# A change to a kernel

A Trainium2 kernel in raw Bass. Each change is traced through the code before it is run; then its result is given, and at the end why.

## The kernel

This version passes the check below. Parts that the changes do not touch are left out, as marked.

~~~python
from contextlib import ExitStack
import numpy as np
import concourse.bass as bass
# ... lines 4 to 9 stand in the diff
P = 128
SEQ = 64
TILES = 16
HEADS, HD = 16, 64
PAIRS = HEADS // 2
DEPTH = 6
WINDOW = 32
# ... lines 17 to 22 left out
def build(nc, a, out):
    ctx = ExitStack()
    with ctx:
        def sb(name, shape, dt=F32):
            return ctx.enter_context(nc.sbuf_tensor(name, shape, dt))
# ... lines 28 to 30 left out
        primed = []
        def sem(name, first=0):
            s = ctx.enter_context(nc.semaphore(name))
            if first:
                primed.append((s, first))
            return s
        k.x = sb("x_all", [P, TILES, P])
        k.y = sb("y_all", [P, TILES, P])
        k.ident = sb("ident", [P, P])
        k.shift = sb("shift", [P, P])
        k.ones = sb("ones", [1, P])
        k.onescol = sb("onescol", [P, 1])
        k.power = sb("power", [P, HEADS])
# ... lines 44 to 50 left out
        k.qT = sb("qT", [P, 2, PAIRS, P])
        k.kT = sb("kT", [P, 2, PAIRS, P])
        k.v2 = sb("v2", [P, 2, 2, 512])
        k.logit = sb("logit", [P, 2, HEADS, SEQ])
        k.prob = sb("prob", [P, 2, HEADS, SEQ])
        k.probT = sb("probT", [P, PAIRS, P])
        k.oT = sb("oT", [P, PAIRS, P])
        k.top = sb("top", [P, 2, HEADS])
        k.den = sb("den", [P, 2, HEADS])
        k.rden = sb("rden", [P, 2, HEADS])
        k.w0 = pb("w0", [P, 1024])
        k.w1 = pb("w1", [P, 1024])
        k.w2 = pb("w2", [P, 1024])
        k.pt = pb("pt", [P, 512])
        k.py = pb("py", [P, 512])
# ... lines 66 to 69 left out
        k.a_ty = k.a_ty.rearrange("p (h n) -> p h n", h=PAIRS)
        k.a_lo = sb("a_lo", [P, PAIRS])
        k.a_to0 = sb("a_to0", [P, PAIRS])
        k.a_to1 = sb("a_to1", [1, P])
        k.a_mask = sb("a_mask", [P, SEQ])
        k.b_wqkv = sb("b_wqkv", [P, 3072])
        k.b_wo = sb("b_wo", [P, PAIRS, P])
        k.b_scales = sb("b_scales", [P, 4 * HD])
        k.rope = sb("rope", [P, 4 * HD])
        k.rot = sb("rot", [P, 4, HD])
        k.band = sb("band", [P, SEQ])
        k.ytile = sb("ytile", [P, 2, P])
# ... lines 82 to 90 stand in the diff
        k.c_b2 = sb("c_b2", [1, P])
        k.xs = sb("xs", [P, 2, 4, P])
        k.xnT = sb("xnT", [P, 2, 512])
        k.gate = sb("gate", [P, 3, 512])
        k.hid = sb("hid", [P, 3, 512])
        k.stats4 = sb("stats4", [P, TILES, 6])
# ... lines 97 to 103 left out
        k.s_v = sb("s_v", [P, 2, 2, PAIRS, 2, 8])
        k.s_rows = sb("s_rows", [P, P])
        k.s_oT = sb("s_oT", [P, P])
        k.wmax = sb("wmax", [P, 4])
        k.wmaxT = sb("wmaxT", [4, 1])
        k.wdiag = sb("wdiag", [4, 4])
# ... lines 110 to 115 stand in the diff
        k.f_ws = sb("f_ws", [P, 1])
        k.f_bias = sb("f_bias", [P, P])
        k.f_scale = sb("f_scale", [P, TILES])
        k.f_rscale = sb("f_rscale", [P, TILES])
        k.m_proj = sb("m_proj", [P, 9, 4, P])
        k.m_bfc = sb("m_bfc", [P, 9, 4])
# ... lines 122 to 129 left out
        k.m_tri = sb("m_tri", [P, SEQ])
# ... lines 131 to 137 left out
        k.s_k8 = wide(k.straight).rearrange("p (s j n) -> p s j n", s=2, j=8)
        k.m_scaled = wide(k.xs).rearrange("p (s j n) -> p s j n", s=2, j=4)
        k.f_int, k.f_mag = (wide(k.sq)[:, i * P:(i + 1) * P].bitcast(mybir.dt.int32) for i in range(2))
        k.f_val, k.f_low = (wide(k.sq)[:, i * P:(i + 1) * P] for i in range(2, 4))
        k.f_q, k.f_qT = (k.prob[:, i, :, :].rearrange("p h n -> p (h n)").bitcast(BF16)
                         .rearrange("p (t n) -> p t n", n=P) for i in range(2))
        k.m_xT = k.qT[:, :, :, :].rearrange("p a h n -> p (a h n)").rearrange("p (q n) -> p q n", q=4)
        k.m_projT = k.kT[:, :, :, :].rearrange("p a h n -> p (a h n)")
        k.m_sq = k.logit[:, :, :, :].rearrange("p a h n -> p (a h n)")
        k.m_greater = k.sq[:, 0, :, :].rearrange("p h n -> p (h n)").rearrange("p (t m) -> p t m", t=TILES)
        k.m_equal = k.sq[:, 1, :, :].rearrange("p h n -> p (h n)").rearrange("p (t m) -> p t m", t=TILES)
        k.m_gateT = k.v2[0:9, :, :, :].rearrange("p a b n -> p (a b n)")
        k.m_hid = [b[:, :, :, :].rearrange("p a h n -> p (a h n)").rearrange("p (c n) -> p c n", c=4)
                   for b in (k.straight, k.turned)]
        k.loaded = sem("loaded")
        k.stored = sem("stored")
        k.consts = sem("consts")
        k.powers = sem("powers")
        k.primed = sem("primed")
        k.xT_psum = sem("xT_psum", PHANTOM)
        k.xT_ready = sem("xT_ready", PHANTOM)
        k.q_psum = sem("q_psum", PHANTOM)
        k.k_psum = sem("k_psum", PHANTOM)
        k.v_psum = sem("v_psum", PHANTOM)
        k.qT_ready = sem("qT_ready", PHANTOM)
        k.kT_ready = sem("kT_ready", PHANTOM)
        k.v_ready = sem("v_ready", PHANTOM)
        k.s_psum = sem("s_psum", PHANTOM)
        k.masked = sem("masked", PHANTOM)
        k.top_ready = sem("top_ready", PHANTOM)
        k.shifted = sem("shifted", PHANTOM)
# ... lines 169 to 171 left out
        k.prob_ready = sem("prob_ready", PHANTOM)
        k.pT_psum = sem("pT_psum", PHANTOM)
        k.pT_ready = sem("pT_ready", PHANTOM)
        k.o_psum = sem("o_psum", PHANTOM)
        k.oT_ready = sem("oT_ready", PHANTOM)
        k.y_psum = sem("y_psum", PHANTOM)
        k.updated = sem("updated", PHANTOM)
        k.ctx_loaded = [sem("ctx_even"), sem("ctx_odd")]
        k.norm = Names()
        k.norm.stat = sem("norm_stat", PHANTOM)
        k.norm.mv = sem("norm_mv", PHANTOM)
        k.norm.eps = sem("norm_eps", PHANTOM)
        k.norm.rstd = sem("norm_rstd", PHANTOM)
        k.norm.normed = sem("norm_normed", PHANTOM)
# ... lines 186 to 189 left out
        k.all_normed = sem("all_normed")
        B = PHANTOM + TILES
        k.b_loaded = sem("b_loaded")
        k.rot_ready = sem("rot_ready")
        k.y_copied = sem("y_copied", B)
        k.half_shifted = sem("half_shifted", B)
        k.q_squared = sem("q_squared", B)
        k.k_squared = sem("k_squared", B)
        k.q_turned = sem("q_turned", B)
# ... lines 199 to 208 stand in the diff
        k.k_final = sem("k_final", B)
        k.qT_psum = sem("qT_psum", B)
        k.kT_psum = sem("kT_psum", B)
        k.c_loaded = sem("c_loaded")
        k.sh_psum = sem("sh_psum", PHANTOM)
        k.xs_low = sem("xs_low", PHANTOM)
# ... lines 215 to 226 left out
        k.y_done = sem("y_done", PHANTOM)
        k.d = Names()
        k.d.xT_psum = sem("small_xT_psum", PHANTOM)
        k.d.xT_ready = sem("small_xT_ready", PHANTOM)
        k.d.q_psum = sem("small_q_psum", PHANTOM)
        k.d.k_psum = sem("small_k_psum", PHANTOM)
        k.d.v_psum = sem("small_v_psum", PHANTOM)
        k.d.q_ready = sem("small_q_ready", PHANTOM)
        k.d.k8_ready = sem("small_k8_ready", PHANTOM)
        k.d.v_ready = sem("small_v_ready", PHANTOM)
        k.d.s_psum = sem("small_s_psum", PHANTOM)
        k.d.top = sem("small_top", PHANTOM)
        k.d.shifted = sem("small_shifted", PHANTOM)
# ... lines 240 to 242 left out
        k.d.pT_psum = sem("small_pT_psum", PHANTOM)
        k.d.pT_ready = sem("small_pT_ready", PHANTOM)
        k.d.o_psum = sem("small_o_psum", PHANTOM)
        k.d.rows = sem("small_rows", PHANTOM)
        k.d.o_turned = sem("small_o_turned", PHANTOM)
        k.d.oT_ready = sem("small_oT_ready", PHANTOM)
        k.d.y_psum = sem("small_y_psum", PHANTOM)
        k.d.updated = sem("small_updated", PHANTOM)
        k.quant = Names()
        k.quant.wmax = sem("quant_wmax")
        k.quant.turned = sem("quant_turned")
        k.quant.diag = sem("quant_diag")
        k.quant.spread = sem("quant_spread")
        k.quant.done = sem("quant_done")
# ... lines 257 to 259 left out
        k.f.turned = sem("fp8_turned")
        k.f.qT = sem("fp8_qT")
        k.f.product = sem("fp8_product")
        k.f.done = sem("fp8_done")
        k.e = []
        for n in (2, 3):
# ... lines 266 to 268 left out
            e.turned = sem(f"experts{n}_turned")
# ... lines 270 to 276 left out
            e.done = sem(f"experts{n}_done")
# ... lines 278 to 287 left out
        e.norm2 = sem("experts3_norm2")
        e.floor = sem("experts3_floor")
        e.rnorm = sem("experts3_rnorm")
# ... lines 291 to 293 left out
        out_psum, scaled, added = (sem("experts_" + name, PHANTOM) for name in ("out_psum", "scaled", "added"))
# ... lines 295 to 300 left out
        def _(sp):
            sync_program(nc, sp, k, a, out)
        @block.tensor
        def _(pe):
            tensor_program(nc, pe, k)
        @block.scalar
        def _(act):
            scalar_program(nc, act, k)
        @block.vector
        def _(dve):
            vector_program(nc, dve, k)
        @block.gpsimd
        def _(pool):
# ... lines 314 to 316 left out
def steps(eng, first, step):
    with eng.Fori(1, TILES - 2, 2) as t:
        step(first + t, 1, t)
        step(first + t + 1, 0, t + 1)
    step(first + (TILES - 1), 1, TILES - 1)
def tile(ap, t):
    return ap[:, t, :] if isinstance(t, int) else ap[:, bass.ds(t, 1), :].rearrange("p a n -> p (a n)")
def cross0_tensor(pe, k, first):
    def front(T, s):
# ... lines 326 to 346 left out
    def step(T, s, t):
        front(T, s)
        attend_tail_tensor(pe, k, T - 1, 1 - s, k.a_ty, k.a_to1, k.qT_ready)
        wait_apart(pe, k, k.qT_ready, T + 1)
        pe.wait_ge(k.kT_ready, T + 1)
        scores_tensor(pe, k, s)
# ... lines 353 to 358 left out
def wait_apart(eng, k, s, value):
    if not isinstance(value, int):
        eng.to_reg(value)
    eng.wait_ge(k.consts, 5)
    eng.wait_ge(s, value)
# ... lines 364 to 367 left out
def scores_tensor(pe, k, s):
    for h in range(PAIRS):
        for p in range(2):
            for b in range(2):
                r = slice(64 * p, 64 * p + 64)
                c = slice(64 * b, 64 * b + 64)
                mm = pe.matmul(k.w1[c, 512 * p + 64 * h:512 * p + 64 * h + 64], k.qT[r, s, h, c],
                               k.kT[r, s, h, c], start=True, stop=True)
    mm.then_inc(k.s_psum, 1)
def attend_tail_tensor(pe, k, T, s, w_out, b_out, w0_free, ahead=1):
# ... lines 378 to 380 left out
        mm = pe.transpose(k.w2[:, h * P:(h + 1) * P], k.prob[:, s, 2 * h:2 * h + 2, :].rearrange("p a m -> p (a m)"), k.ident[:, :])
# ... lines 382 to 395 left out
        mm = pe.matmul(k.py[:, 0:P], k.oT[:, h, :], w_out[:, h, :],
                       start=(h == 0), stop=(b_out is None and h == PAIRS - 1))
    if b_out is not None:
        mm = pe.matmul(k.py[:, 0:P], k.ones[0:1, :], b_out[0:1, :], start=False, stop=True)
    mm.then_inc(k.y_psum, 1)
def cross0_scalar(act, k, first):
    def front(T, s):
        act.wait_ge(k.xT_psum, T + 1)
        act.copy(k.xT[:, s, :], k.pt[:, 0:P]).then_inc(k.xT_ready, 1)
    def fill(T, s):
        act.wait_ge(k.k_psum, T + 1)
        act.copy(k.kT[:, s, :, :], k.w1[:, :]).then_inc(k.kT_ready, 1)
        act.wait_ge(k.v_psum, T + 1)
        act.copy(k.v2[:, s, :, :], k.w2[:, :]).then_inc(k.v_ready, 1)
    def step(T, s, t):
        front(T, s)
        exp_scalar(act, k, T - 1, 1 - s, 0.125)
        fill(T, s)
        probT_scalar(act, k, T - 1)
# ... lines 415 to 419 left out
def exp_scalar(act, k, T, s, scale):
    act.wait_ge(k.shifted, T + 1)
    act.activation(k.prob[:, s, :, :], k.logit[:, s, :, :], ACT.Exp, scale=scale).then_inc(k.exp_ready, 1)
def probT_scalar(act, k, T):
    act.wait_ge(k.pT_psum, T + 1)
    act.wait_ge(k.o_psum, T)
    act.copy(k.probT[:, :, :], k.w2[:, :]).then_inc(k.pT_ready, 1)
def softmax_shift_vector(dve, k, T, s, mask):
    dve.wait_ge(k.s_psum, T + 1)
    flat = k.logit[:, s, :, :]
    dve.tensor_tensor(flat.rearrange("p (h a) m -> p a h m", a=2),
                      k.w1[:, :].rearrange("p (a h m) -> p a h m", a=2, m=SEQ),
                      mask[:, None, None, :].broadcast_to([P, 2, PAIRS, SEQ]), ALU.add).then_inc(k.masked, 1)
    dve.wait_ge(k.masked, T + 1)
    dve.tensor_reduce(k.top[:, s, :], flat, AX.X, ALU.max).then_inc(k.top_ready, 1)
    dve.wait_ge(k.top_ready, T + 1)
    dve.tensor_tensor(flat, flat, k.top[:, s, :, None].broadcast_to([P, HEADS, SEQ]),
                      ALU.subtract).then_inc(k.shifted, 1)
def softmax_sum_vector(dve, k, T, s):
    dve.wait_ge(k.exp_ready, T + 1)
    dve.tensor_reduce(k.den[:, s, :], k.prob[:, s, :, :], AX.X,
                      ALU.add).then_inc(k.den_ready, 1)
    dve.wait_ge(k.den_ready, T + 1)
    dve.reciprocal(k.rden[:, s, :], k.den[:, s, :]).then_inc(k.rden_ready, 1)
def softmax_scale_gpsimd(pool, k, T, s):
    pool.wait_ge(k.rden_ready, T + 1)
    flat = k.prob[:, s, :, :]
    pool.tensor_tensor(flat, flat, k.rden[:, s, :, None].broadcast_to([P, HEADS, SEQ]),
                       ALU.mult).then_inc(k.prob_ready, 1)
# ... lines 449 to 455 left out
def rstd_gpsimd(pool, k, n, T, s):
    pool.wait_ge(n.mv, T + 1)
    pool.tensor_tensor(k.rstd[:, s, :], k.mv[:, s, 1:2], k.eps[:, 0:1], ALU.add).then_inc(n.eps, 1)
    pool.wait_ge(n.eps, T + 1)
    pool.tensor_tensor(k.rstd[:, s, :], k.rstd[:, s, :], k.power[:, 0:1], ALU.pow).then_inc(n.rstd, 1)
def cross0_vector(dve, k, first):
    def norm(T, s, t):
        rows = tile(k.x, t)
        stats_vector(dve, k, k.norm, T, s, rows)
        dve.wait_ge(k.xT_psum, T - 1)
        normalise_vector(dve, k, k.norm, T, s, rows, k.normed[:, s, :]).then_inc(k.norm.normed, 1)
    def q_bias(T, s):
        dve.wait_ge(k.q_psum, T + 1)
        dve.tensor_tensor(k.qT[:, s, :, :], k.w0[:, :].rearrange("p (h n) -> p h n", n=P),
                          k.a_lo[:, :, None].broadcast_to([P, PAIRS, P]), ALU.add).then_inc(k.qT_ready, 1)
    def tail(T, t):
        dve.wait_ge(k.o_psum, T + 1)
        dve.wait_ge(k.y_psum, T)
        dve.tensor_tensor(k.oT[:, :, :], k.w0[:, :].rearrange("p (h n) -> p h n", n=P),
                          k.a_to0[:, :, None].broadcast_to([P, PAIRS, P]), ALU.add).then_inc(k.oT_ready, 1)
        dve.wait_ge(k.y_psum, T + 1)
        dve.tensor_tensor(tile(k.x, t), tile(k.x, t), k.py[:, 0:P], ALU.add).then_inc(k.updated, 1)
    def step(T, s, t):
        norm(T, s, t)
        softmax_shift_vector(dve, k, T - 1, 1 - s, k.a_mask)
        q_bias(T, s)
        softmax_sum_vector(dve, k, T - 1, 1 - s)
        tail(T - 1, t - 1)
# ... lines 484 to 486 left out
    last = first + TILES - 1
# ... lines 488 to 490 left out
def cross0_gpsimd(pool, k, first):
    def step(T, s, t):
        rstd_gpsimd(pool, k, k.norm, T, s)
        softmax_scale_gpsimd(pool, k, T - 1, 1 - s)
    rstd_gpsimd(pool, k, k.norm, first, 0)
    steps(pool, first, step)
    softmax_scale_gpsimd(pool, k, first + TILES - 1, 1)
def fresh_vector(dve, k, n):
    with dve.Fori(0, TILES) as t:
# ... lines 500 to 505 left out
    for t in range(TILES):
        last = dve.tensor_scalar(k.y[:, t, :], k.x[:, t, :], k.mv4[:, t, 0:1], k.rstd4[:, t:t + 1],
                                 ALU.subtract, ALU.mult)
    last.then_inc(k.all_normed, 1)
def fresh_gpsimd(pool, k, n):
    pool.wait_ge(k.all_mv, n)
    pool.tensor_tensor(k.rstd4[:, :], k.mv4[:, :, 1], k.eps[:, 0:1].broadcast_to([P, TILES]),
                       ALU.add).then_inc(k.all_eps, 1)
# ... lines 514 to 676 stand in the diff
        pe.wait_ge(k.xnT_ready, Q)
        pe.matmul(k.pt[:, 0:256].rearrange("p (j d) -> p j d", j=4), k.shift[:, :], k.y[:, 4 * q:4 * q + 4, 64:P],
                  start=True, stop=True).then_inc(k.sh_psum, 1)
        pe.wait_ge(k.quad_normed, Q + 1)
        pe.wait_ge(k.xs_high, Q + 1)
        for j in range(4):
            mm = pe.transpose(k.pt[:, j * P:(j + 1) * P], k.xs[:, s, j, :], k.ident[:, :])
        mm.then_inc(k.quad_turned, 1)
    def hidden(Q, s):
        pe.wait_ge(k.xnT_ready, Q + 1)
        for c, (at, n) in enumerate(CHUNKS):
            w = (k.w0, k.w1, k.w2)[c]
# ... lines 689 to 692 left out
    def output(Q):
        pe.wait_ge(k.y_done, Q)
# ... lines 695 to 702 left out
    pe.wait_ge(k.updated, first + TILES)
# ... lines 704 to 709 left out
def gated_scalar(act, k, first, qfirst):
    def front(Q, q, s):
        act.wait_ge(k.quad_turned, Q - 1)
        act.copy(k.xs[:, s, :, 0:64], k.y[:, 4 * q:4 * q + 4, 0:64]).then_inc(k.xs_low, 1)
        act.wait_ge(k.sh_psum, Q + 1)
        act.copy(k.xs[:, s, :, 64:P], k.pt[:, 0:256].rearrange("p (j d) -> p j d", j=4)).then_inc(k.xs_high, 1)
# ... lines 716 to 721 left out
    act.wait_ge(k.updated, first + TILES)
# ... lines 723 to 728 left out
def gated_vector(dve, k, first, qfirst):
    def front(Q, q, s):
        dve.wait_ge(k.xs_low, Q + 1)
        dve.wait_ge(k.xs_high, Q + 1)
        for j in range(4):
            last = dve.bn_stats(k.stats4[:, 4 * s + j, :], k.xs[:, s, j, :])
        last.then_inc(k.quad_stat, 1)
        wait_apart(dve, k, k.quad_stat, Q + 1)
        for j in range(4):
            last = dve.bn_aggr(k.mv4[:, 4 * s + j, :], k.stats4[:, 4 * s + j, :])
        last.then_inc(k.quad_mv, 1)
        dve.wait_ge(k.quad_rstd, Q + 1)
        for j in range(4):
            last = dve.tensor_scalar(k.xs[:, s, j, :], k.xs[:, s, j, :], k.mv4[:, 4 * s + j, 0:1],
                                     k.rstd4[:, 4 * s + j:4 * s + j + 1], ALU.subtract, ALU.mult)
        last.then_inc(k.quad_normed, 1)
        dve.wait_ge(k.quad_turned, Q + 1)
        dve.tensor_scalar(k.xnT[:, s, :], k.pt[:, :], k.c_cols[:, 0:1], k.c_cols[:, 1:2],
                          ALU.mult, ALU.add).then_inc(k.xnT_ready, 1)
    def hidden(Q):
        for c, (at, n) in enumerate(CHUNKS):
            dve.wait_ge(k.gated, 3 * Q + (c + 1))
            dve.wait_ge(k.out_psum, Q)
            dve.scalar_tensor_tensor(out=k.hid[0:n, c, :], in0=(k.w0, k.w1, k.w2)[c][0:n, 512:1024],
                                     scalar=k.c_cols[0:n, 2 + c:3 + c], in1=k.gate[0:n, c, :],
                                     op0=ALU.add, op1=ALU.mult).then_inc(k.hid_ready, 1)
    def output(Q, q):
        dve.wait_ge(k.out_psum, Q + 1)
        rows = k.y[:, 4 * q:4 * q + 4, :].rearrange("p j n -> p (j n)")
        dve.tensor_tensor(rows, rows, k.py[:, :], ALU.add).then_inc(k.y_done, 1)
# ... lines 759 to 765 left out
def gated_gpsimd(pool, k, first, qfirst):
    for q in range(QUADS):
# ... lines 768 to 770 left out
        pool.tensor_tensor(r, k.mv4[:, 4 * s:4 * s + 4, 1], k.eps[:, 0:4], ALU.add).then_inc(k.quad_eps, 1)
        pool.wait_ge(k.quad_eps, Q + 1)
        pool.tensor_tensor(r, r, k.power[:, 0:4], ALU.pow).then_inc(k.quad_rstd, 1)
def small_tensor(pe, k, n):
    d, first = k.d, PHANTOM + TILES * n
    def front(T, s):
        pe.wait_ge(k.norm.normed, T + (TILES + 1))
        pe.wait_ge(d.v_ready, T)
        pe.transpose(k.pt[:, 0:P], k.normed[:, s, :], k.ident[:, :]).then_inc(d.xT_psum, 1)
        pe.wait_ge(k.ctx_loaded[s], 8 * (T - s - first) + (16 + 128 * (n + 1)))
        pe.wait_ge(d.oT_ready, T - 1)
        pe.matmul(k.w0[:, 512:512 + P], k.s_w[:, n, 1, :], k.ctxT[:, s, :], start=True, stop=True).then_inc(d.k_psum, 1)
        pe.wait_ge(d.xT_ready, T + 1)
        pe.wait_ge(d.rows, T - 1)
        pe.matmul(k.w0[:, 0:P], k.s_w[:, n, 0, :], k.xT[:, s, :], start=True, stop=True).then_inc(d.q_psum, 1)
        for p in range(2):
            for b in range(2):
                mm = pe.matmul(k.pt[64 * p:64 * p + 64, 64 * b:64 * b + 64], k.ctxT[:, s, 64 * b:64 * b + 64],
                               k.s_w[:, n, 2, 64 * p:64 * p + 64], start=True, stop=True)
        mm.then_inc(d.v_psum, 1)
    def scores(T, s):
# ... lines 792 to 800 left out
    def tail(T, s, ahead=1):
# ... lines 802 to 821 left out
    def step(T, s, t):
        front(T, s)
        tail(T - 1, 1 - s)
        scores(T, s)
# ... lines 826 to 829 left out
def small_scalar(act, k, n, scale):
    d, first = k.d, PHANTOM + TILES * n
    def front(T, s):
        act.wait_ge(d.xT_psum, T + 1)
        act.copy(k.xT[:, s, :], k.pt[:, 0:P]).then_inc(d.xT_ready, 1)
        act.wait_ge(d.q_psum, T + 1)
        act.activation(k.s_qT[:, s, :], k.w0[:, 0:P], ACT.Identity, bias=k.s_cols[:, n, 0:1]).then_inc(d.q_ready, 1)
        act.wait_ge(d.v_psum, T + 1)
        for p in range(2):
            last = act.copy(k.s_v[64 * p:64 * p + 64, s, :, :, p, :],
                            k.pt[64 * p:64 * p + 64, 0:P].rearrange("p (b h d) -> p b h d", b=2, d=8))
        last.then_inc(d.v_ready, 1)
# ... lines 842 to 844 left out
    def tail(T):
        act.wait_ge(d.pT_psum, T + 1)
        act.wait_ge(d.o_psum, T)
        act.copy(k.probT[:, :, :], k.w2[:, :]).then_inc(d.pT_ready, 1)
        act.wait_ge(d.o_turned, T + 1)
        act.wait_ge(d.y_psum, T)
        act.activation(k.s_oT[:, :], k.w0[:, 512:512 + P], ACT.Identity,
                       bias=k.s_cols[:, n, 2:3]).then_inc(d.oT_ready, 1)
    def step(T, s, t):
        exp(T - 1, 1 - s)
        front(T, s)
        tail(T - 1)
    front(first, 0)
    steps(act, first, step)
    last = first + TILES - 1
    exp(last, 1)
    tail(last)
def small_vector(dve, k, n):
    d, first = k.d, PHANTOM + TILES * n
    def norm(T, s, t):
        rows = tile(k.x, t)
        stats_vector(dve, k, k.norm, T + TILES, s, rows)
        dve.wait_ge(d.xT_psum, T - 1)
        normalise_vector(dve, k, k.norm, T + TILES, s, rows, k.normed[:, s, :]).then_inc(k.norm.normed, 1)
# ... lines 869 to 885 left out
    def tail(T, s, t):
        dve.wait_ge(d.o_psum, T + 1)
        dve.wait_ge(d.rden, T + 1)
        dve.wait_ge(d.o_turned, T)
        dve.tensor_tensor(k.s_rows[:, :].rearrange("p (h d) -> p h d", d=8),
                          k.w0[:, 0:P].rearrange("p (h d) -> p h d", d=8),
                          k.rden[:, s, :, None].broadcast_to([P, HEADS, 8]), ALU.mult).then_inc(d.rows, 1)
        dve.wait_ge(d.y_psum, T + 1)
        dve.tensor_tensor(tile(k.x, t), tile(k.x, t), k.py[:, 0:P], ALU.add).then_inc(d.updated, 1)
    def step(T, s, t):
        softmax(T - 1, 1 - s)
        norm(T, s, t)
        keys(T, s)
        total(T - 1, 1 - s)
        tail(T - 1, 1 - s, t - 1)
# ... lines 901 to 903 left out
    last = first + TILES - 1
# ... lines 905 to 907 left out
def small_gpsimd(pool, k, n):
    first = PHANTOM + TILES * n
    def step(T, s, t):
        rstd_gpsimd(pool, k, k.norm, T + TILES, s)
# ... lines 912 to 945 left out
def fp8_vector(dve, k):
# ... lines 947 to 962 left out
    for t in range(TILES):
# ... lines 964 to 966 left out
        last = dve.scalar_tensor_tensor(out=k.x[:, t, :], in0=w[:, (t % 8) * P:(t % 8 + 1) * P],
# ... lines 968 to 970 left out
def fp8_tensor(pe, k):
    f, turned = k.f, k.w0[:, :].bitcast(BF16)
# ... lines 973 to 975 left out
        mm = pe.transpose(turned[:, t * P:(t + 1) * P], k.f_q[:, t, :], k.ident16[:, :])
# ... lines 977 to 982 left out
        mm = pe.matmul(w[:, (t % 8) * P:(t % 8 + 1) * P], k.f_qT[:, t, :], k.f_w[:, :], start=True, stop=True)
        if t % 8 == 7:
            mm.then_inc(f.product, 1)
def fp8_scalar(act, k):
    f, turned = k.f, k.w0[:, :].bitcast(BF16)
# ... lines 988 to 1053 left out
        mm = pe.transpose(w[0:ne, (t % 8) * P:(t % 8 + 1) * P], k.m_gate[:, t, 0:ne], k.ident[:, :])
# ... lines 1055 to 1062 left out
        mm = pe.matmul(w[:, (t % 8) * P:(t % 8 + 1) * P], k.m_gateT[0:ne, t * P:(t + 1) * P], k.m_brow[0:ne, :],
                       start=True, stop=True)
# ... lines 1065 to 1151 left out
def experts_gpsimd(pool, k, e, ne, similar):
# ... lines 1153 to 1161 left out
    with pool.Fori(0, QUADS) as q:
        for i in range(ne):
# ... lines 1164 to 1167 left out
            pool.tensor_tensor(rows, rows, k.m_scaled[:, i % 2, :, :], ALU.add).then_inc(e.added, 1)
# ... lines 1169 to 1182 left out
def load_local(sp, k, a, d):
    row = (lambda x: x[d]) if isinstance(d, int) else (lambda x: x[bass.ds(d, 1)].rearrange("a p n -> p (a n)"))
    sp.dma_start(k.b_wqkv[:, :], row(a["b_wqkv"])).then_inc(k.b_loaded, 16)
    sp.dma_start(k.b_wo[:, :, :].rearrange("p h n -> p (h n)"), row(a["b_wo"])).then_inc(k.b_loaded, 16)
# ... lines 1187 to 1196 left out
def small_ctx(sp, k, a, n):
    first, ctx = PHANTOM + TILES * n, a["ctxT"]
    before = (k.v_psum, PHANTOM + TILES) if n == 0 else (k.d.v_psum, first)
    for s in range(2):
        sp.wait_ge(*before)
        sp.dma_start(k.ctxT[:, s, :], ctx[s, :, :]).then_inc(k.ctx_loaded[s], 16)
    with sp.Fori(2, TILES - 1, 2) as t:
        for s in range(2):
            sp.wait_ge(k.d.v_psum, t + s + (first - 1))
# ... lines 1206 to 1218 left out
def sync_program(nc, sp, k, a, out):
    first = PHANTOM
# ... lines 1221 to 1227 left out
    with sp.Fori(2, TILES - 1, 2) as t:
        for s in range(2):
            sp.wait_ge(k.v_psum, t + s + first - 1)
            sp.dma_start(k.ctxT[:, s, :], ctx[bass.ds(t + s, 1), :, :].rearrange("a p n -> p (a n)")
                         ).then_inc(k.ctx_loaded[s], 16)
    sp.wait_ge(k.updated, PHANTOM + TILES)
    load_experts(sp, k, a, 2, k.e[0], 9)
    with sp.Fori(1, DEPTH) as d:
        sp.wait_ge(k.updated, d * TILES + (PHANTOM + TILES))
        load_local(sp, k, a, d)
        sp.wait_ge(k.y_done, d * QUADS + PHANTOM)
# ... lines 1239 to 1241 left out
    sp.wait_ge(k.e[0].done, 2)
    load_experts(sp, k, a, 3, k.e[1], 8)
    small_ctx(sp, k, a, 2)
    sp.wait_ge(k.e[1].done, 2)
    sp.dma_start(out.rearrange("(t p) d -> p t d", p=P), k.x[:, :, :]).then_inc(k.stored, 16)
    sp.wait_ge(k.stored, 16)
def tensor_program(nc, pe, k):
    pe.wait_ge(k.loaded, 16 * N_LOADS)
    pe.wait_ge(k.consts, 5)
# ... lines 1251 to 1255 left out
    pe.wait_ge(k.y_done, PHANTOM + DEPTH * QUADS)
    small_tensor(pe, k, 0)
    fp8_tensor(pe, k)
    pe.wait_ge(k.f.done, 1)
# ... lines 1260 to 1262 left out
    pe.wait_ge(k.d.updated, PHANTOM + 2 * TILES)
# ... lines 1264 to 1266 left out
    pe.wait_ge(experts2.done, 2)
    quantise_tensor(pe, k)
    small_tensor(pe, k, 2)
    pe.wait_ge(experts3.loaded, 16 * EXPERT3_LOADS)
    pe.wait_ge(k.d.updated, PHANTOM + 3 * TILES)
    experts_prelude_tensor(pe, k, experts3, True)
    experts_tensor(pe, k, experts3, 8)
    experts_bias_tensor(pe, k, experts3, 8)
def scalar_program(nc, act, k):
# ... lines 1276 to 1282 stand in the diff
    fp8_scalar(act, k)
    small_scalar(act, k, 1, 1.0)
    experts_scalar(act, k, k.e[0], 9, False, ACT.Gelu_apprx_tanh)
    small_scalar(act, k, 2, 8 ** -0.5)
    experts_scalar(act, k, k.e[1], 8, True, ACT.Gelu)
def vector_program(nc, dve, k):
    dve.memset(k.ones[:, :], 1.0).then_inc(k.consts, 1)
    dve.memset(k.sT[:, :, :], 0.0).then_inc(k.consts, 1)
    dve.memset(k.s_v[:, :, :, :, :, :], 0.0)
    dve.memset(k.m_gate[:, :, 8:9], 1.0)
# ... lines 1293 to 1298 stand in the diff
    def run(first, qfirst):
        local_vector(dve, k, first)
        gated_vector(dve, k, first, qfirst)
    layers(dve, run)
    dve.wait_ge(k.y_done, PHANTOM + DEPTH * QUADS)
    dve.tensor_tensor(k.x[:, :, :], k.x[:, :, :], k.y[:, :, :], ALU.add).then_inc(k.x_done, 1)
    dve.wait_ge(k.x_done, 1)
    small_vector(dve, k, 0)
    dve.wait_ge(k.d.updated, PHANTOM + TILES)
# ... lines 1308 to 1311 left out
    dve.wait_ge(k.d.updated, PHANTOM + 2 * TILES)
# ... lines 1313 to 1316 left out
    dve.wait_ge(k.d.updated, PHANTOM + 3 * TILES)
    fresh_vector(dve, k, 4)
    experts_vector(dve, k, k.e[1], 8, True)
def gpsimd_program(nc, pool, k):
    pool.memset(k.ident[:, :], 0.0).then_inc(k.powers, 1)
    pool.memset(k.power[:, :], -0.5).then_inc(k.powers, 1)
    pool.memset(k.eps[:, :], EPS).then_inc(k.powers, 1)
    pool.wait_ge(k.powers, 3)
    pool.affine_select(out=k.ident[:, :], in_=k.ident[:, :], compare_op=ALU.not_equal, fill=1.0, base=0,
                       pattern=[[-1, P]], channel_multiplier=1).then_inc(k.consts, 1)
    pool.wait_ge(k.consts, 4)
# ... lines 1328 to 1336 stand in the diff
    fresh_gpsimd(pool, k, 2)
    small_gpsimd(pool, k, 1)
    fresh_gpsimd(pool, k, 3)
    experts_gpsimd(pool, k, k.e[0], 9, False)
    small_gpsimd(pool, k, 2)
    fresh_gpsimd(pool, k, 4)
    experts_gpsimd(pool, k, k.e[1], 8, True)
def tables():
    f = np.float32
    half = np.arange(0, HD, 2, dtype=f)
    t = np.arange(SEQ, dtype=f)
    angle = t[:, None] * (f(1.0) / f(10000.0) ** (half / f(HD)))[None, :]
    base = (half + f(0.4 * HD)) / f(1.4 * HD)
    grow = base[None, :] ** ((t - SEQ // 2) / (WINDOW // 2))[:, None]
# ... lines 1351 to 1353 left out
    i, j = np.arange(SEQ)[:, None], np.arange(SEQ)[None, :]
    band = np.where((i < j) | (i > j + WINDOW), f(-1e30), f(0)).astype(f)
    shift = np.eye(P, k=1, dtype=f)
# ... lines 1357 to 1360 left out
def layout(i):
# ... lines 1362 to 1380 left out
    w2 = np.zeros((DEPTH, 3 * P, P), np.float32)
# ... lines 1382 to 1402 left out
    both = (lambda routed, shared: np.concatenate([routed, shared[None]]))
# ... lines 1404 to 1427 left out
~~~

## The check

Each version is built for the chip and then run in the instruction-level simulator with its race detector on. The run must end, and the outputs must be finite and agree with the reference within bounds. A version can fail by a data race, a semaphore race, a deadlock, NaN or inf, wrong values, a read of memory that it has not written, or a refusal by the build. The simulator fills memory that was never written with NaN and refuses most reads of bytes that still belong to an earlier tile.

## Change 1, to the kernel above

~~~diff
--- before.py
+++ after.py
@@ -4,6 +4,7 @@
 from concourse import mybir
 F32 = mybir.dt.float32
 BF16 = mybir.dt.bfloat16
+I32 = mybir.dt.int32
 ALU = mybir.AluOpType
 ACT = mybir.ActivationFunctionType
 AX = mybir.AxisListType
@@ -82,9 +83,11 @@
         k.sT = sb("sT", [P, 2, P])
         k.straight = sb("straight", [P, 2, HEADS, HD])
         k.turned = sb("turned", [P, 2, HEADS, HD])
+        k.straights = [k.straight, sb("straight_odd", [P, 2, HEADS, HD])]
         k.sq = sb("sq", [P, 2, HEADS, HD])
         k.norm2 = sb("norm2", [P, 2, HEADS])
-        k.rnorm = sb("rnorm", [P, 2, HEADS])
+        k.newton = sb("newton", [P, 2, HEADS])
+        k.rnorms = sb("rnorms", [P, 2, 2, HEADS])
         k.c_w1 = sb("c_w1", [P, 2 * HID])
         k.c_w2 = sb("c_w2", [P, 3, P])
         k.c_cols = sb("c_cols", [P, 8])
@@ -110,6 +113,7 @@
         k.ones4 = sb("ones4", [4, P])
         k.wstep = sb("wstep", [P, 4])
         k.wrstep = sb("wrstep", [P, 4])
+        k.band16 = sb("band16", [P, SEQ], BF16)
         k.ident16 = sb("ident16", [P, P], BF16)
         k.f_bytes = sb("f_bytes", [P, P], mybir.dt.uint8)
         k.f_w = sb("f_w", [P, P], BF16)
@@ -199,10 +203,7 @@
         k.k_turned = sem("k_turned", B)
         k.q_norm2 = sem("q_norm2", B)
         k.k_norm2 = sem("k_norm2", B)
-        k.q_floor = sem("q_floor", B)
-        k.k_floor = sem("k_floor", B)
-        k.q_rnorm = sem("q_rnorm", B)
-        k.k_rnorm = sem("k_rnorm", B)
+        k.newton_step = sem("newton_step", NEWTON * B)
         k.q_added = sem("q_added", B)
         k.k_added = sem("k_added", B)
         k.q_final = sem("q_final", B)
@@ -514,163 +515,239 @@
     pool.wait_ge(k.all_eps, n)
     pool.tensor_tensor(k.rstd4[:, :], k.rstd4[:, :], k.power[:, 0:1].broadcast_to([P, TILES]),
                        ALU.pow).then_inc(k.all_rstd, 1)
+BEHIND = 3
+def local_steps(eng, first, step):
+    def single(i):
+        step(first + i, i % 2, i, [0 <= i + n < TILES for n in (2, 1, 0, -1, -2, -3)])
+    every = [True] * 6
+    for i in range(3):
+        single(i)
+    with eng.Fori(3, TILES - 4, 2) as t:
+        step(first + t, 1, t, every)
+        step(first + t + 1, 0, t + 1, every)
+    for i in range(TILES - 3, TILES + BEHIND):
+        single(i)
 def local_tensor(pe, k, first):
-    def front(T, s):
+    def step(T, s, t, has):
+        _, after, this, before, before2, before3 = has
+        if this:
+            pe.wait_ge(k.half_shifted, T + 1)
+            if before2:
+                pe.wait_ge(k.qT_ready, T - 1)
+            for c in range(2):
+                mm = pe.matmul(k.w0[:, 512 * c:512 * c + 512], k.sT[:, s, :], k.b_wqkv[:, 512 * c:512 * c + 512],
+                               start=True, stop=True)
+            mm.then_inc(k.q_psum, 1)
+        if before3:
+            pe.wait_ge(k.oT_ready, T - 2)
+            pe.wait_ge(k.updated, T - 3)
+            for h in range(PAIRS):
+                mm = pe.matmul(k.py[:, 0:P], k.oT[:, h, :], k.b_wo[:, h, :], start=(h == 0), stop=(h == PAIRS - 1))
+            mm.then_inc(k.y_psum, 1)
+        if this:
+            if before2:
+                pe.wait_ge(k.shifted, T - 1)
+            for c in range(2):
+                mm = pe.matmul(k.w1[:, 512 * c:512 * c + 512], k.sT[:, s, :],
+                               k.b_wqkv[:, 1024 + 512 * c:1536 + 512 * c], start=True, stop=True)
+            mm.then_inc(k.k_psum, 1)
+        if before:
+            for b in range(2):
+                for p in range(2):
+                    mm = pe.matmul(k.w2[64 * p:64 * p + 64, 512 * b:512 * b + 512],
+                                   k.sT[:, 1 - s, 64 * b:64 * b + 64], k.b_wqkv[:, 2048 + 512 * p:2560 + 512 * p],
+                                   start=True, stop=True)
+            mm.then_inc(k.v_psum, 1)
+        if after:
+            turn_y(T + 1, 1 - s)
+        if before:
+            if this:
+                pe.wait_ge(k.q_turned, T + 1)
+            pe.wait_ge(k.q_final, T)
+            for h in range(PAIRS):
+                mm = pe.transpose(k.w0[:, h * P:(h + 1) * P],
+                                  k.straights[1 - s][:, 0, 2 * h:2 * h + 2, :].rearrange("p a d -> p (a d)"), k.ident[:, :])
+            mm.then_inc(k.qT_psum, 1)
+        if before2:
+            if before:
+                pe.wait_ge(k.v_ready, T)
+            pe.wait_ge(k.prob_ready, T - 1)
+            for h in range(PAIRS):
+                mm = pe.transpose(k.w2[:, h * P:(h + 1) * P],
+                                  k.prob[:, s, 2 * h:2 * h + 2, :].rearrange("p a m -> p (a m)"), k.ident[:, :])
+            mm.then_inc(k.pT_psum, 1)
+        if before:
+            if this:
+                pe.wait_ge(k.k_turned, T + 1)
+            pe.wait_ge(k.k_final, T)
+            for h in range(PAIRS):
+                mm = pe.transpose(k.w1[:, h * P:(h + 1) * P],
+                                  k.straights[1 - s][:, 1, 2 * h:2 * h + 2, :].rearrange("p a d -> p (a d)"), k.ident[:, :])
+            mm.then_inc(k.kT_psum, 1)
+        if before2:
+            wait_apart(pe, k, k.pT_ready, T - 1)
+            for n in range(PAIRS):
+                for p in range(2):
+                    h = (n + 4 * p) % PAIRS
+                    for b in range(2):
+                        r = slice(64 * p, 64 * p + 64)
+                        mm = pe.matmul(k.w2[r, h * P + 64 * b:h * P + 64 * b + 64],
+                                       k.v2[r, s, b, 64 * h:64 * h + 64], k.probT[r, h, 64 * b:64 * b + 64],
+                                       start=True, stop=True)
+            mm.then_inc(k.o_psum, 1)
+        if before:
+            wait_apart(pe, k, k.kT_ready, T)
+            pe.wait_ge(k.qT_ready, T)
+            for p in range(2):
+                r = slice(64 * p, 64 * p + 64)
+                for b in range(2):
+                    pe.matmul(k.w1[64 * b:64 * b + 64, 512 * p:512 * p + 512], k.ident16[r, r],
+                              k.band16[r, None, :].broadcast_to([SEQ, PAIRS, SEQ]), start=True, stop=False,
+                              skip_group_check=True)
+            for h in range(PAIRS):
+                for p in range(2):
+                    for b in range(2):
+                        r = slice(64 * p, 64 * p + 64)
+                        c = slice(64 * b, 64 * b + 64)
+                        mm = pe.matmul(k.w1[c, 512 * p + 64 * h:512 * p + 64 * h + 64], k.qT[r, 1 - s, h, c],
+                                       k.kT[r, 1 - s, h, c], start=False, stop=True, skip_group_check=True)
+            mm.then_inc(k.s_psum, 1)
+    def turn_y(T, s):
         pe.wait_ge(k.y_copied, T + 1)
         pe.wait_ge(k.half_shifted, T)
         pe.transpose(k.pt[:, 0:P], k.ytile[:, s, :], k.ident[:, :]).then_inc(k.xT_psum, 1)
-        pe.wait_ge(k.half_shifted, T + 1)
-        pe.wait_ge(k.oT_ready, T - 1)
-        for c in range(2):
-            mm = pe.matmul(k.w0[:, 512 * c:512 * c + 512], k.sT[:, s, :], k.b_wqkv[:, 512 * c:512 * c + 512],
-                           start=True, stop=True)
-        mm.then_inc(k.q_psum, 1)
-        pe.wait_ge(k.masked, T)
-        for c in range(2):
-            mm = pe.matmul(k.w1[:, 512 * c:512 * c + 512], k.sT[:, s, :],
-                           k.b_wqkv[:, 1024 + 512 * c:1536 + 512 * c], start=True, stop=True)
-        mm.then_inc(k.k_psum, 1)
-        pe.wait_ge(k.kT_ready, T)
-        for b in range(2):
-            for p in range(2):
-                mm = pe.matmul(k.w2[64 * p:64 * p + 64, 512 * b:512 * b + 512],
-                               k.sT[:, s, 64 * b:64 * b + 64], k.b_wqkv[:, 2048 + 512 * p:2560 + 512 * p],
-                               start=True, stop=True)
-        mm.then_inc(k.v_psum, 1)
-    def turn(T, s):
-        pe.wait_ge(k.q_final, T + 1)
-        pe.wait_ge(k.k_turned, T + 1)
-        pe.wait_ge(k.k_squared, T + 1)
-        for h in range(PAIRS):
-            mm = pe.transpose(k.w1[:, h * P:(h + 1) * P],
-                              k.straight[:, 0, 2 * h:2 * h + 2, :].rearrange("p a d -> p (a d)"), k.ident[:, :])
-        mm.then_inc(k.qT_psum, 1)
-        pe.wait_ge(k.k_final, T + 1)
-        pe.wait_ge(k.v_ready, T + 1)
-        pe.wait_ge(k.pT_ready, T)
-        for h in range(PAIRS):
-            mm = pe.transpose(k.w2[:, h * P:(h + 1) * P],
-                              k.straight[:, 1, 2 * h:2 * h + 2, :].rearrange("p a d -> p (a d)"), k.ident[:, :])
-        mm.then_inc(k.kT_psum, 1)
-        wait_apart(pe, k, k.qT_ready, T + 1)
-        pe.wait_ge(k.kT_ready, T + 1)
-        scores_tensor(pe, k, s)
-    def step(T, s, t):
-        front(T, s)
-        local_w0_free(T + 1)
-        attend_tail_tensor(pe, k, T - 1, 1 - s, k.b_wo, None, k.q_turned)
-        turn(T, s)
-    def local_w0_free(value):
-        pe.wait_ge(k.q_squared, value)
+    pe.wait_ge(k.consts, 6)
     pe.wait_ge(k.b_loaded, B_LOADS * (first - PHANTOM))
-    front(first, 0)
-    turn(first, 0)
-    steps(pe, first, step)
-    attend_tail_tensor(pe, k, first + (TILES - 1), 1, k.b_wo, None, k.q_turned, ahead=0)
-def local_scalar(act, k, first):
-    def front(T, s):
+    turn_y(first, 0)
+    local_steps(pe, first, step)
+def local_scalar(act, k, first, qfirst):
+    def copy_y(T, s, t):
+        act.copy(k.ytile[:, s, :], tile(k.y, t)).then_inc(k.y_copied, 1)
+    def shift(T, s):
         act.wait_ge(k.xT_psum, T + 1)
-        act.wait_ge(k.v_psum, T - 1)
         act.copy(k.sT[0:64, s, :], k.pt[0:64, 0:P])
         act.copy(k.sT[64:P, s, :].rearrange("p (b n) -> p b n", b=2)[:, :, 1:SEQ],
                  k.pt[64:P, 0:P].rearrange("p (b n) -> p b n", b=2)[:, :, 0:SEQ - 1]).then_inc(k.half_shifted, 1)
-    def fill(T, s):
-        act.wait_ge(k.q_psum, T + 1)
-        act.wait_ge(k.q_norm2, T)
-        act.activation(k.sq[:, 0, :, :], k.w0[:, :], ACT.Square).then_inc(k.q_squared, 1)
-        act.wait_ge(k.k_psum, T + 1)
-        act.wait_ge(k.k_norm2, T)
-        act.activation(k.sq[:, 1, :, :], k.w1[:, :], ACT.Square).then_inc(k.k_squared, 1)
-        act.wait_ge(k.v_psum, T + 1)
-        act.copy(k.v2[:, s, :, :], k.w2[:, :]).then_inc(k.v_ready, 1)
-    def tail(T):
-        probT_scalar(act, k, T)
-        act.wait_ge(k.o_psum, T + 1)
-        act.wait_ge(k.y_psum, T)
-        act.copy(k.oT[:, :, :], k.w0[:, :]).then_inc(k.oT_ready, 1)
-    def turned(T, s):
-        act.wait_ge(k.qT_psum, T + 1)
-        act.copy(k.qT[:, s, :, :], k.w1[:, :]).then_inc(k.qT_ready, 1)
-        act.wait_ge(k.kT_psum, T + 1)
-        act.copy(k.kT[:, s, :, :], k.w2[:, :]).then_inc(k.kT_ready, 1)
-    def step(T, s, t):
-        front(T, s)
-        exp_scalar(act, k, T - 1, 1 - s, 8.0)
-        fill(T, s)
-        tail(T - 1)
-        turned(T, s)
-    front(first, 0)
-    fill(first, 0)
-    turned(first, 0)
-    steps(act, first, step)
-    last = first + (TILES - 1)
-    exp_scalar(act, k, last, 1, 8.0)
-    tail(last)
+    def step(T, s, t, has):
+        after2, after, this, before, before2, _ = has
+        if this:
+            act.wait_ge(k.q_psum, T + 1)
+            act.wait_ge(k.q_norm2, T)
+            act.activation(k.sq[:, 0, :, :], k.w0[:, :], ACT.Square).then_inc(k.q_squared, 1)
+        if before2:
+            exp_scalar(act, k, T - 2, s, 8.0)
+        if this:
+            act.wait_ge(k.k_psum, T + 1)
+            act.wait_ge(k.k_norm2, T)
+            act.activation(k.sq[:, 1, :, :], k.w1[:, :], ACT.Square).then_inc(k.k_squared, 1)
+        if before:
+            act.wait_ge(k.v_psum, T)
+            act.copy(k.v2[:, 1 - s, :, :], k.w2[:, :]).then_inc(k.v_ready, 1)
+        if after:
+            shift(T + 1, 1 - s)
+        if after2:
+            copy_y(T + 2, s, t + 2)
+        if before:
+            act.wait_ge(k.qT_psum, T)
+            act.copy(k.qT[:, 1 - s, :, :], k.w0[:, :]).then_inc(k.qT_ready, 1)
+        if before2:
+            act.wait_ge(k.pT_psum, T - 1)
+            act.copy(k.probT[:, :, :], k.w2[:, :]).then_inc(k.pT_ready, 1)
+        if before:
+            act.wait_ge(k.kT_psum, T)
+            act.copy(k.kT[:, 1 - s, :, :], k.w1[:, :]).then_inc(k.kT_ready, 1)
+        if before2:
+            act.wait_ge(k.o_psum, T - 1)
+            act.copy(k.oT[:, :, :], k.w2[:, :]).then_inc(k.oT_ready, 1)
+    act.wait_ge(k.all_normed, 1)
+    act.wait_ge(k.y_done, qfirst)
+    copy_y(first, 0, 0)
+    copy_y(first + 1, 1, 1)
+    shift(first, 0)
+    local_steps(act, first, step)
+NEWTON = 11
 def local_vector(dve, k, first):
-    def rotate(T, i, w, turned, squared, norm2):
+    def rotate(T, s, i, w, turned, squared, transposed, added):
         dve.wait_ge(squared, T + 1)
-        dve.wait_ge(k.qT_psum if i == 0 else k.kT_psum, T)
+        dve.wait_ge(transposed, T - 1)
         heads = w[:, :].rearrange("p (h d) -> p h d", d=HD)
-        dve.tensor_tensor(k.straight[:, i, :, :], heads,
+        dve.tensor_tensor(k.straights[s][:, i, :, :], heads,
                           k.rot[:, 2 * i, None, :].broadcast_to([P, HEADS, HD]), ALU.mult)
+        dve.wait_ge(added, T)
         half = HD // 2
         for to, of in ((slice(0, half), slice(half, HD)), (slice(half, HD), slice(0, half))):
             last = dve.tensor_tensor(k.turned[:, i, :, to], heads[:, :, of],
                                      k.rot[:, 2 * i + 1, None, to].broadcast_to([P, HEADS, half]), ALU.mult)
         last.then_inc(turned, 1)
-        dve.tensor_reduce(k.norm2[:, i, :], k.sq[:, i, :, :], AX.X, ALU.add).then_inc(norm2, 1)
-    def q_rotate(T):
-        rotate(T, 0, k.w0, k.q_turned, k.q_squared, k.q_norm2)
-    def k_rotate(T):
-        rotate(T, 1, k.w1, k.k_turned, k.k_squared, k.k_norm2)
-    def tail(T, t):
-        dve.wait_ge(k.y_psum, T + 1)
-        dve.tensor_tensor(tile(k.y, t), tile(k.y, t), k.py[:, 0:P], ALU.add).then_inc(k.updated, 1)
-    def step(T, s, t):
-        softmax_shift_vector(dve, k, T - 1, 1 - s, k.band)
-        q_rotate(T)
-        softmax_sum_vector(dve, k, T - 1, 1 - s)
-        k_rotate(T)
-        tail(T - 1, t - 1)
+    def reciprocal_norms(T, s):
+        m, u = k.norm2[:, :, :], k.newton[:, :, :]
+        r = k.rnorms[:, s, :, :]
+        dve.wait_ge(k.q_norm2, T + 1)
+        dve.wait_ge(k.k_norm2, T + 1)
+        dve.tensor_scalar(m, m, 1e-24, None, ALU.max).then_inc(k.newton_step, 1)
+        done = T * NEWTON + 1
+        dve.wait_ge(k.newton_step, done)
+        dve.tensor_scalar(r.bitcast(I32), m.bitcast(I32), -0.5, float(0x5f3759df), ALU.mult,
+                          ALU.add).then_inc(k.newton_step, 1)
+        for n in range(3):
+            dve.wait_ge(k.newton_step, T * NEWTON + (2 + 3 * n))
+            dve.tensor_tensor(u, r, r, ALU.mult).then_inc(k.newton_step, 1)
+            dve.wait_ge(k.newton_step, T * NEWTON + (3 + 3 * n))
+            dve.scalar_tensor_tensor(out=u, in0=u, scalar=-0.5, in1=m, op0=ALU.mult,
+                                     op1=ALU.mult).then_inc(k.newton_step, 1)
+            dve.wait_ge(k.newton_step, T * NEWTON + (4 + 3 * n))
+            dve.scalar_tensor_tensor(out=r, in0=u, scalar=1.5, in1=r, op0=ALU.add,
+                                     op1=ALU.mult).then_inc(k.newton_step, 1)
+    def step(T, s, t, has):
+        _, _, this, _, before2, before3 = has
+        if before2:
+            scores = k.w1[:, :].rearrange("p (a h m) -> p h a m", a=2, m=SEQ)
+            by_pair = (lambda ap: ap.rearrange("p (h a) -> p h a", a=2))
+            dve.wait_ge(k.s_psum, T - 1)
+            dve.tensor_reduce(by_pair(k.top[:, s, :]), scores, AX.X, ALU.max).then_inc(k.top_ready, 1)
+            dve.wait_ge(k.top_ready, T - 1)
+            dve.tensor_tensor(k.logit[:, s, :, :].rearrange("p (h a) m -> p h a m", a=2), scores,
+                              by_pair(k.top[:, s, :])[:, :, :, None].broadcast_to([P, PAIRS, 2, SEQ]),
+                              ALU.subtract).then_inc(k.shifted, 1)
+        if this:
+            rotate(T, s, 0, k.w0, k.q_turned, k.q_squared, k.qT_psum, k.q_added)
+        if before2:
+            softmax_sum_vector(dve, k, T - 2, s)
+        if this:
+            rotate(T, s, 1, k.w1, k.k_turned, k.k_squared, k.kT_psum, k.k_added)
+        if before3:
+            dve.wait_ge(k.y_psum, T - 2)
+            dve.tensor_tensor(tile(k.y, t - 3), tile(k.y, t - 3), k.py[:, 0:P], ALU.add).then_inc(k.updated, 1)
+        if this:
+            for i, norm2 in enumerate((k.q_norm2, k.k_norm2)):
+                dve.tensor_reduce(k.norm2[:, i, :], k.sq[:, i, :, :], AX.X, ALU.add).then_inc(norm2, 1)
+            reciprocal_norms(T, s)
     dve.wait_ge(k.b_loaded, B_LOADS * (first - PHANTOM))
     dve.tensor_tensor(k.rot[:, :, :].rearrange("p a d -> p (a d)"), k.rope[:, :], k.b_scales[:, :],
                       ALU.mult).then_inc(k.rot_ready, 1)
     dve.wait_ge(k.rot_ready, (first - PHANTOM) // TILES)
-    q_rotate(first)
-    k_rotate(first)
-    steps(dve, first, step)
-    last = first + (TILES - 1)
-    softmax_shift_vector(dve, k, last, 1, k.band)
-    softmax_sum_vector(dve, k, last, 1)
-    tail(last, TILES - 1)
-def local_gpsimd(pool, k, first, qfirst):
-    def copy(T, s, t):
-        wait_apart(pool, k, k.xT_psum, T - 1)
-        pool.tensor_copy(k.ytile[:, s, :], tile(k.y, t)).then_inc(k.y_copied, 1)
-    def finish(T, i, turned, norm2, floor, rnorm, added, final):
-        wait_apart(pool, k, norm2, T + 1)
-        pool.tensor_scalar(k.rnorm[:, i, :], k.norm2[:, i, :], 1e-24, None, ALU.max).then_inc(floor, 1)
-        pool.wait_ge(floor, T + 1)
-        pool.tensor_tensor(k.rnorm[:, i, :], k.rnorm[:, i, :], k.power[:, :], ALU.pow).then_inc(rnorm, 1)
+    local_steps(dve, first, step)
+def local_gpsimd(pool, k, first):
+    def norm(T, s, i, added, final):
+        pool.wait_ge(added, T + 1)
+        pool.tensor_tensor(k.straights[s][:, i, :, :], k.straights[s][:, i, :, :],
+                           k.rnorms[:, s, i, :, None].broadcast_to([P, HEADS, HD]), ALU.mult).then_inc(final, 1)
+    def add(T, s, i, turned, added):
         pool.wait_ge(turned, T + 1)
-        pool.tensor_tensor(k.straight[:, i, :, :], k.straight[:, i, :, :], k.turned[:, i, :, :],
+        pool.tensor_tensor(k.straights[s][:, i, :, :], k.straights[s][:, i, :, :], k.turned[:, i, :, :],
                            ALU.add).then_inc(added, 1)
-        pool.wait_ge(added, T + 1)
-        pool.wait_ge(rnorm, T + 1)
-        pool.tensor_tensor(k.straight[:, i, :, :], k.straight[:, i, :, :],
-                           k.rnorm[:, i, :, None].broadcast_to([P, HEADS, HD]), ALU.mult).then_inc(final, 1)
-    def both(T):
-        finish(T, 0, k.q_turned, k.q_norm2, k.q_floor, k.q_rnorm, k.q_added, k.q_final)
-        finish(T, 1, k.k_turned, k.k_norm2, k.k_floor, k.k_rnorm, k.k_added, k.k_final)
-    def step(T, s, t):
-        copy(T, s, t)
-        softmax_scale_gpsimd(pool, k, T - 1, 1 - s)
-        both(T)
-    pool.wait_ge(k.y_done, qfirst)
-    copy(first, 0, 0)
-    both(first)
-    steps(pool, first, step)
-    softmax_scale_gpsimd(pool, k, first + (TILES - 1), 1)
+    def step(T, s, t, has):
+        _, _, this, before, before2, _ = has
+        if before:
+            pool.wait_ge(k.newton_step, T * NEWTON)
+            norm(T - 1, 1 - s, 0, k.q_added, k.q_final)
+            norm(T - 1, 1 - s, 1, k.k_added, k.k_final)
+        if before2:
+            softmax_scale_gpsimd(pool, k, T - 2, s)
+        if this:
+            add(T, s, 0, k.q_turned, k.q_added)
+            add(T, s, 1, k.k_turned, k.k_added)
+    local_steps(pool, first, step)
 QUADS = TILES // 4
 def gated_tensor(pe, k, first, qfirst):
     def front(Q, q, s):
@@ -1276,7 +1353,7 @@
     act.wait_ge(k.consts, 5)
     cross0_scalar(act, k, PHANTOM)
     def run(first, qfirst):
-        local_scalar(act, k, first)
+        local_scalar(act, k, first, qfirst)
         gated_scalar(act, k, first, qfirst)
     layers(act, run)
     small_scalar(act, k, 0, 8 ** -0.5)
@@ -1293,6 +1370,7 @@
     dve.memset(k.onescol[:, :], 1.0)
     dve.memset(k.ones4[:, :], 1.0).then_inc(k.consts, 1)
     dve.wait_ge(k.loaded, 16 * N_LOADS)
+    dve.tensor_copy(k.band16[:, :], k.band[:, :]).then_inc(k.consts, 1)
     cross0_vector(dve, k, PHANTOM)
     dve.wait_ge(k.updated, PHANTOM + TILES)
     fresh_vector(dve, k, 1)
@@ -1328,9 +1406,8 @@
     pool.tensor_copy(k.ident16[:, :], k.ident[:, :]).then_inc(k.consts, 1)
     cross0_gpsimd(pool, k, PHANTOM)
     fresh_gpsimd(pool, k, 1)
-    pool.wait_ge(k.all_normed, 1)
     def run(first, qfirst):
-        local_gpsimd(pool, k, first, qfirst)
+        local_gpsimd(pool, k, first)
         gated_gpsimd(pool, k, first, qfirst)
     layers(pool, run)
     small_gpsimd(pool, k, 0)
~~~

### Trace

1. The hunks in order.
 - Adds the dtype alias `I32`.
 - Adds SBUF `straight_odd` (8 KiB per partition), `newton`, `rnorms` (two slots) and `band16`; drops `rnorm`.
 - Replaces four floor/rnorm semaphores with `newton_step`, primed to `NEWTON * B`.
 - Adds `local_steps`, with three peeled trips, a loop, and a drain to i = 18.
 - Rewrites the tensor program: q and its transpose use w0, k and its transpose plus scores use w1, and v, probT and o use w2. The mask becomes a matmul of `ident16` with `band16`.
 - Moves the `ytile` copy to ScalarE, the reciprocal norms to VectorE, and leaves two phases on GpSimd.
 - Passes `qfirst` to `local_scalar`.
 - Adds a `band16` copy on VectorE that increments `consts`.
 - Moves the `all_normed` wait from GpSimd to ScalarE.

2. Space: the additions are about 8 KiB + 128 B + 128 B net + 128 B. The total cannot be formed because allocations are left out. This is not the deciding point.

3. Count of `consts`. Printed increments before the change are `k.ones` (1), `k.sT` (2) and `k.ones4` (3) on VectorE, and the `affine_select` (4) and `ident16` copy (5) on GpSimd. `pool.wait_ge(k.consts, 4)` needed all four of the first group, because the fifth comes after it on GpSimd. `wait_ge(k.consts, 5)` needed all five. Neither wait could be met by a different set.

4. After the change, VectorE runs `dve.wait_ge(k.loaded, 16 * N_LOADS)` and then `dve.tensor_copy(k.band16...).then_inc(k.consts, 1)`. Does anything place this increment after GpSimd's wait for 4? The printed VectorE lines before it wait only on `loaded`, which DMAs increment. Nothing printed makes those DMAs wait for the identity. The value 4 can therefore be `ones`, `sT`, `ones4` and `affine_select`, or the three memsets and `band16`. In the second case GpSimd passes without completion of `ident` and copies it. The Trainium skill's GPSIMD page says consecutive Pool instructions are no barrier between the Q7 cores, so that wait has real work to do.

5. The same question for the value 5. TensorE does `pe.wait_ge(k.loaded, 16 * N_LOADS)` then `pe.wait_ge(k.consts, 5)`; ScalarE also has `act.wait_ge(k.consts, 5)`. The former full set meets 5, and so do the three memsets, `affine_select` and `band16` without `ident16`. The sixth increment is unordered with these startup waits. Only `local_tensor` was given `pe.wait_ge(k.consts, 6)`, which asks for all six and correctly covers `ident16` and `band16` before the mask matmul. The 4 and 5 waits stay ambiguous: a semaphore race at the start of the kernel.

6. Mask matmul operands: `ident16` and `band16` are both BF16 in SBUF, output is a 512-column fp32 bank. The `start=True` matmuls cover each 64-partition half of both w1 banks, then scores accumulate with `start=False`. By the skill's PSUM page, flags clear only the quadrants written, so the halves stay independent. `kT_ready >= T` proves that the w1 transposes have been copied first. This closes.

7. Warm-up trips, with first = F. The flags are (i+2, i+1, i, i-1, i-2, i-3). At i = 0 only `this`, `after` and `after2` hold. TensorE writes q(F) to w0 and k(F) to w1, then `turn_y(F+1)`. It does not wait on `q_turned` or `k_turned`, since those sit under `if before`.

8. At i = 1, T = F+1. TensorE waits `half_shifted >= T+1 = F+2`; `qT_ready` is skipped since `before2` is false. It then writes q(F+1) to w0. Does F+2 imply that VectorE has read q(F)? ScalarE at i = 0 does the square of w0, the square of w1, then `shift(F+1, 1)`, which gives F+2. Its waits are `q_psum`, `q_norm2 >= F`, `k_psum`, `k_norm2 >= F` and `xT_psum`. The norm counts F belong to work before this tile. None depends on VectorE's `rotate(F...)`.

9. VectorE needs three tensor_tensor passes over w0 after `q_squared >= F+1`, then three over w1. TensorE may overwrite w0 and w1 meanwhile. `pe.wait_ge(k.q_turned, T + 1)` comes only later in trip 1. This is a data race and a possible PSUM collision, which the skill's PSUM page calls a hardware error. It occurs in the first local layer, after cross attention.

10. Middle trip, T = F+5. Trip F+4 already waited `q_turned >= F+5` and `k_turned >= F+5`, which cover tile F+4. `qT_ready >= F+4` covers the w0 transposes of tile F+3. `shifted >= F+4` covers the scores of F+3 in w1. The steady loop is ordered; step 9 is confined to the warm-up.

11. Loop bounds: Fori(3, 12, 2) takes t = 3, 5, 7, 9, 11 and covers 3 to 12; singles take 13 to 18. At i = 18 only `before3` holds, and `y_psum >= T-2` matches tile 15. No trip is lost.

12. Newton count: one floor, one seed and nine updates make 11. For tile T the first increment is T·11+1 and the last (T+1)·11. GpSimd in step T waits `T * NEWTON`, exactly tile T-1. Apart from the priming, only VectorE increments it. Can `rnorms[s]` be overwritten while tile T-2 is being normalised? `rotate` at T waits `qT_psum` and `kT_psum >= T-1`, which follow both final norms for T-2. This closes. The seed uses fp32 arithmetic on int32 views; three refinements absorb that rounding.

13. Probability slots: `exp(T-2, s)` overwrites `prob[s]` of T-4. `shifted` for T-2 follows its `s_psum`, and TensorE issued `pT_psum` for T-4 earlier, with transposes completing in order. This closes.

14. Two faults stand. The `consts` ambiguity is met first, at startup, and is present on every schedule, because waits for 4 and 5 admit different increment sets. The unguarded w0/w1 overwrite on trip 1 comes later. The forecast is a semaphore race reported first, with a data race as the alternative.

Verdict before the run: it fails with a semaphore race (chance of passing: 4 in 100).

### Result

The version failed with a semaphore race.

~~~text
SemaphoreRace: DVE (I-4787) increments semaphore 102:consts from 5 to 6 and is not ordered after Pool (I-6783)'s wait for it >= 4, which can be met by Pool (I-6779) (incremented it to 4) and also by this update: on hardware the wait may pass after either.
~~~

## Why change 1 failed

Another version passed the same check. Against the failing version:

~~~diff
--- before.py
+++ after.py
@@ -157,7 +157,7 @@
         k.stored = sem("stored")
         k.consts = sem("consts")
         k.powers = sem("powers")
-        k.primed = sem("primed")
+        k.band_ready = sem("band_ready")
         k.xT_psum = sem("xT_psum", PHANTOM)
         k.xT_ready = sem("xT_ready", PHANTOM)
         k.q_psum = sem("q_psum", PHANTOM)
@@ -534,6 +534,8 @@
             pe.wait_ge(k.half_shifted, T + 1)
             if before2:
                 pe.wait_ge(k.qT_ready, T - 1)
+            elif before:
+                pe.wait_ge(k.q_turned, T)
             for c in range(2):
                 mm = pe.matmul(k.w0[:, 512 * c:512 * c + 512], k.sT[:, s, :], k.b_wqkv[:, 512 * c:512 * c + 512],
                                start=True, stop=True)
@@ -547,11 +549,15 @@
         if this:
             if before2:
                 pe.wait_ge(k.shifted, T - 1)
+            elif before:
+                pe.wait_ge(k.k_turned, T)
             for c in range(2):
                 mm = pe.matmul(k.w1[:, 512 * c:512 * c + 512], k.sT[:, s, :],
                                k.b_wqkv[:, 1024 + 512 * c:1536 + 512 * c], start=True, stop=True)
             mm.then_inc(k.k_psum, 1)
         if before:
+            if before2 and not before3:
+                wait_apart(pe, k, k.v_ready, T - 1)
             for b in range(2):
                 for p in range(2):
                     mm = pe.matmul(k.w2[64 * p:64 * p + 64, 512 * b:512 * b + 512],
@@ -563,6 +569,8 @@
         if before:
             if this:
                 pe.wait_ge(k.q_turned, T + 1)
+            else:
+                pe.wait_ge(k.qT_ready, T - 1)
             pe.wait_ge(k.q_final, T)
             for h in range(PAIRS):
                 mm = pe.transpose(k.w0[:, h * P:(h + 1) * P],
@@ -579,6 +587,8 @@
         if before:
             if this:
                 pe.wait_ge(k.k_turned, T + 1)
+            else:
+                pe.wait_ge(k.shifted, T - 1)
             pe.wait_ge(k.k_final, T)
             for h in range(PAIRS):
                 mm = pe.transpose(k.w1[:, h * P:(h + 1) * P],
@@ -616,7 +626,7 @@
         pe.wait_ge(k.y_copied, T + 1)
         pe.wait_ge(k.half_shifted, T)
         pe.transpose(k.pt[:, 0:P], k.ytile[:, s, :], k.ident[:, :]).then_inc(k.xT_psum, 1)
-    pe.wait_ge(k.consts, 6)
+    pe.wait_ge(k.band_ready, 1)
     pe.wait_ge(k.b_loaded, B_LOADS * (first - PHANTOM))
     turn_y(first, 0)
     local_steps(pe, first, step)
@@ -1370,7 +1380,7 @@
     dve.memset(k.onescol[:, :], 1.0)
     dve.memset(k.ones4[:, :], 1.0).then_inc(k.consts, 1)
     dve.wait_ge(k.loaded, 16 * N_LOADS)
-    dve.tensor_copy(k.band16[:, :], k.band[:, :]).then_inc(k.consts, 1)
+    dve.tensor_copy(k.band16[:, :], k.band[:, :]).then_inc(k.band_ready, 1)
     cross0_vector(dve, k, PHANTOM)
     dve.wait_ge(k.updated, PHANTOM + TILES)
     fresh_vector(dve, k, 1)
~~~

The new `dve.tensor_copy(k.band16[:, :], k.band[:, :]).then_inc(k.consts, 1)` makes a sixth increment of `consts`, after only `dve.wait_ge(k.loaded, 16 * N_LOADS)`. GpSimd's `pool.wait_ge(k.consts, 4)` needed exactly three VectorE memset increments plus the `affine_select` increment, because the fifth increment follows that wait. Now `ones`, `sT`, `ones4` and `band16` also make four. In the simulated order DVE (I-4787) took the count from 5 to 6, yet nothing orders it after Pool (I-6783)'s wait, nor after the increment of Pool (I-6779), which met that wait.

The deciding rule comes from the message: a wait must not be satisfiable by an unordered alternative update.

The repair declares `band_ready`, increments it from the copy and waits `pe.wait_ge(k.band_ready, 1)`. `consts` returns to five increments. This cures the ambiguity: both `band16` and its reader remain ordered.

Harm on a chip is unclear. The message says the wait may pass after either update, but `affine_select` and the `ident16` copy both start at partition 0, and the GPSIMD page has each core finish its own share before the next instruction. A bad identity is therefore not established (not run).

The trace in hindsight. Step 4 decided it, and the message names the wait for 4 that it traced. Step 4 errs in the reason it gives for "so that wait has real work to do": the cited hazard needs a different core as writer, while `affine_select` and the `ident16` copy cover the same partitions from start 0, each core reading its own share. The step 9 race was not reported by this run. The passing version lacks it, with added waits on `q_turned` and `k_turned` at trip 1. Step 4's claim that no DMA waits for the identity rested partly on left-out sync lines; the message settles it. Step 2's space doubt is not the reported failure.

To carry over. When a producer is added to a semaphore that already counts several engines' setup work, recheck every lower threshold for a second set of increments that can reach it, and not just the new wait for the raised total.
